# A change to a kernel

A Trainium2 kernel in raw Bass for eight cores. Each change is traced through the code before it is run; then its result is given, and at the end why.

## The inputs

From the reference program:

~~~python
kernel_name = 'mk_seq_preln_d1_jaxref_1024_0b9fb0'
def setup_inputs(seed: int = 0):
    np.random.seed(seed)
    _w = jnp.asarray
    def _L0_attn_setup():
        import jax, jax.numpy as jnp
        import numpy as np
        D_MODEL = 1024
        NUM_HEADS = 16
        HEAD_DIM = D_MODEL // NUM_HEADS
        BATCH = 4
        SEQ = 2048
        def circulant(x, c, b):
            d = c.shape[0]
            y = jnp.fft.irfft(jnp.fft.rfft(x, axis=-1) * jnp.fft.rfft(c), n=d, axis=-1)
            return y + b
        key = jax.random.key(seed)
        ks = jax.random.split(key, 9)
        scale = 1.0 / np.sqrt(D_MODEL)
        inp = {'x': jax.random.normal(ks[0], (BATCH, SEQ, D_MODEL), dtype=jnp.float32), 'wq_c': jax.random.normal(ks[1], (D_MODEL,), dtype=jnp.float32) * scale, 'wq_b': jnp.zeros((D_MODEL,), dtype=jnp.float32), 'wk_c': jax.random.normal(ks[2], (D_MODEL,), dtype=jnp.float32) * scale, 'wk_b': jnp.zeros((D_MODEL,), dtype=jnp.float32), 'wv_c': jax.random.normal(ks[3], (D_MODEL,), dtype=jnp.float32) * scale, 'wv_b': jnp.zeros((D_MODEL,), dtype=jnp.float32), 'wo_c': jax.random.normal(ks[4], (D_MODEL,), dtype=jnp.float32) * scale, 'wo_b': jnp.zeros((D_MODEL,), dtype=jnp.float32)}
        return inp
    _L0_attn_in = _L0_attn_setup()
    def _L0_ffn_setup():
        import jax, jax.numpy as jnp
        import numpy as np
        B, S, D = (1, 2048, 1024)
        E, K, F = (8, 2, 1408)
        NS = 2
        SCALE = 2.5
        def _swiglu_mlp(x, wg, wu, wd):
            return jax.nn.silu(x @ wg) * (x @ wu) @ wd
        key = jax.random.key(seed)
        ks = jax.random.split(key, 8)
        s = 0.02
        return {'hidden_states': jax.random.normal(ks[0], (B, S, D), jnp.float32), 'gate_w': jax.random.normal(ks[1], (E, D), jnp.float32) * s, 'w_gate': jax.random.normal(ks[2], (E, D, F), jnp.float32) * s, 'w_up': jax.random.normal(ks[3], (E, D, F), jnp.float32) * s, 'w_down': jax.random.normal(ks[4], (E, F, D), jnp.float32) * s, 'sw_gate': jax.random.normal(ks[5], (D, F * NS), jnp.float32) * s, 'sw_up': jax.random.normal(ks[6], (D, F * NS), jnp.float32) * s, 'sw_down': jax.random.normal(ks[7], (F * NS, D), jnp.float32) * s}
    _L0_ffn_in = _L0_ffn_setup()
    _d = {
        "L0_attn_x": _L0_attn_in["x"],
        "L0_attn_wq_c": _L0_attn_in["wq_c"],
        "L0_attn_wq_b": _L0_attn_in["wq_b"],
        "L0_attn_wk_c": _L0_attn_in["wk_c"],
        "L0_attn_wk_b": _L0_attn_in["wk_b"],
        "L0_attn_wv_c": _L0_attn_in["wv_c"],
        "L0_attn_wv_b": _L0_attn_in["wv_b"],
        "L0_attn_wo_c": _L0_attn_in["wo_c"],
        "L0_attn_wo_b": _L0_attn_in["wo_b"],
        "L0_ffn_gate_w": _L0_ffn_in["gate_w"],
        "L0_ffn_w_gate": _L0_ffn_in["w_gate"],
        "L0_ffn_w_up": _L0_ffn_in["w_up"],
        "L0_ffn_w_down": _L0_ffn_in["w_down"],
        "L0_ffn_sw_gate": _L0_ffn_in["sw_gate"],
        "L0_ffn_sw_up": _L0_ffn_in["sw_up"],
        "L0_ffn_sw_down": _L0_ffn_in["sw_down"],
    }
    _x0 = _d["L0_attn_x"]
    _d["L0_attn_x"] = jax.random.normal(jax.random.fold_in(jax.random.key(seed), 1), (4, 4096, 1024), dtype=_x0.dtype)
    del _x0
    return _d
~~~

## The kernel

This version passes the check below. Parts that the changes do not touch are left out, as marked.

~~~python
import numpy as np
from contextlib import ExitStack
import concourse.bass as bass
import concourse.mybir as mybir
from concourse.bass_utils import run_bass_kernel_spmd
F32 = mybir.dt.float32
BF16 = mybir.dt.bfloat16
I32 = mybir.dt.int32
AF = mybir.ActivationFunctionType
ALU = mybir.AluOpType
AX = mybir.AxisListType
SEQ, OWN, D = 4096, 2048, 1024
NDT = 8
NH, HD, NPAIR = 16, 64, 8
NTF, NTO = 32, 16
NCH = 4
NKC = 8
E, F, FS = 8, 1408, 2816
EPS = 1e-5
NFT, NFS = 11, 22
BLK = 256
NBLK = OWN * 2 // BLK + E - 1
NSLOT = NBLK * BLK
NPR = (NFT + 1) // 2
UA, UR = 0, 2 * NFS
UB = UR + NPR * NBLK
DA, DR = 0, 16
DB = DR + 4 * NBLK
SPC = 32
SPP = SPC * NCH
NSTEP = SPP * NPAIR
NPT = 6
NQK = NCH + NKC
NJOB = NQK + 8
NMM = NQK * NDT + 32 * NDT
V_COST = 0.32
JOB_STEPS = 120
def mms_through(u):
    cost = (NQK * NDT + 32 * NDT * V_COST) * min(1.0, (u + 1) / JOB_STEPS)
    if cost < NQK * NDT:
        return int(cost)
    return min(NMM, NQK * NDT + int((cost - NQK * NDT) / V_COST + 0.01))
def mm_job(m):
    if m < NQK * NDT:
        return m // NDT, m % NDT
    m -= NQK * NDT
    return NQK + m // (4 * NDT), m % (4 * NDT)
def jobs_through(u):
    m = mms_through(u)
    return m // NDT if m < NQK * NDT else NQK + (m - NQK * NDT) // (4 * NDT)
def oproj_job(T, dh):
    c = T // 4
    return (0, 12, 24, 32)[c] + 2 * (T % 4) + dh
def transpose_job(T):
    c = T // 4
    return (8, 20, 40, 44)[c] + T % 4
def oproj_through(at):
    return max(0, min(64, (64 * (at - 13) + 17) // 18))
def build_program():
    nc = bass.Bass("TRN2", target_bir_lowering=False)
    xf = nc.dram_tensor("xf", [SEQ, D], F32, kind="ExternalInput").ap()
    cq = nc.dram_tensor("cq", [D, D], F32, kind="ExternalInput").ap()
    ck = nc.dram_tensor("ck", [D, D], F32, kind="ExternalInput").ap()
    cv = nc.dram_tensor("cv", [D, D], F32, kind="ExternalInput").ap()
    co = nc.dram_tensor("co", [D, D], F32, kind="ExternalInput").ap()
    bT = nc.dram_tensor("bT", [128, 4 * NDT], F32, kind="ExternalInput").ap()
    bvR = nc.dram_tensor("bvR", [128, D], F32, kind="ExternalInput").ap()
    boR = nc.dram_tensor("boR", [128, D], F32, kind="ExternalInput").ap()
    gwT = nc.dram_tensor("gwT", [D, E], F32, kind="ExternalInput").ap()
    wg = nc.dram_tensor("wg", [E, D, F], F32, kind="ExternalInput").ap()
    wu = nc.dram_tensor("wu", [E, D, F], F32, kind="ExternalInput").ap()
    wd = nc.dram_tensor("wd", [E, F, D], F32, kind="ExternalInput").ap()
    swg = nc.dram_tensor("swg", [D, FS], F32, kind="ExternalInput").ap()
    swu = nc.dram_tensor("swu", [D, FS], F32, kind="ExternalInput").ap()
    swd = nc.dram_tensor("swd", [FS, D], F32, kind="ExternalInput").ap()
    out = nc.dram_tensor("out", [OWN, D], F32, kind="ExternalOutput").ap()
    x1s = nc.dram_tensor("x1s", [NTO, 128, D], F32, kind="Internal").ap()
    wgb = nc.dram_tensor("wgb", [E * 128, NDT * F], BF16, kind="Internal").ap()
    wub = nc.dram_tensor("wub", [E * 128, NDT * F], BF16, kind="Internal").ap()
    wdb = nc.dram_tensor("wdb", [E * 128, NFT * D], BF16, kind="Internal").ap()
    xsd = nc.dram_tensor("xsd", [NSLOT, D], BF16, kind="Internal").ap()
    ysd = nc.dram_tensor("ysd", [NSLOT, D], BF16, kind="Internal").ap()
    xr = xf.rearrange("(t p) d -> t p d", p=128)
    outr = out.rearrange("(t p) d -> t p d", p=128)
    with ExitStack() as ctx:
        En = ctx.enter_context
        def sem(name):
            return En(nc.semaphore(name))
        consts = En(nc.sbuf_tensor("consts", [128, 8], F32))
        C_EPS = consts[:, 0:1]
        C_NHALF = consts[:, 1:2]
        C_M12 = consts[:, 4:5]
        identB = En(nc.sbuf_tensor("identB", [128, 128], BF16))
        umat = En(nc.sbuf_tensor("umat", [128, 128], BF16))
        ones = En(nc.sbuf_tensor("ones", [128, 128], BF16))
        biasT = En(nc.sbuf_tensor("biasT", [128, 4 * NDT], F32))
        bv_sb = En(nc.sbuf_tensor("bv_sb", [128, D], F32))
        gw_sb = En(nc.sbuf_tensor("gw_sb", [128, NDT, E], BF16))
        m_ssq = En(nc.sbuf_tensor("m_ssq", [128, NTF], F32))
        m_rstd = En(nc.sbuf_tensor("m_rstd", [128, NTF], F32))
        bst = En(nc.sbuf_tensor("bst", [128, NTF, 12], F32))
        m_mv = En(nc.sbuf_tensor("m_mv", [128, NTF, 2], F32))
        m_negms = En(nc.sbuf_tensor("m_negms", [128, NTF], F32))
        gs_sb = En(nc.sbuf_tensor("gs_sb", [128, 2, 512], BF16))
        tab = En(nc.sbuf_tensor("tab", [128, 441], F32))
# ... lines 106 to 110 left out
        widx = En(nc.sbuf_tensor("widx", [128, NBLK], I32))
        sloti = En(nc.sbuf_tensor("sloti", [128, 2, NTO], I32))
        rt_w1 = En(nc.sbuf_tensor("rt_w1", [128, NTO], F32))
        rt_w2 = En(nc.sbuf_tensor("rt_w2", [128, NTO], F32))
        def at(name, shape, dtype, offset):
            return nc.alloc_sbuf_tensor_at(name, shape, dtype, offset=offset)
        OUT_AT, XN_AT, S2_AT, TOP_AT = 28640, 61408, 126944, 212960
        outT = at("outT", [128, NPAIR, OWN], BF16, OUT_AT)
        xnT = at("xnT", [128, NDT, SEQ], BF16, XN_AT)
        xst = at("xst", [128, 8, D], F32, OUT_AT)
        xnst = at("xnst", [128, 4, D], BF16, TOP_AT)
        zt = at("zt", [128, D], BF16, TOP_AT + 8192)
        tabi = at("tabi", [128, 441], I32, TOP_AT + 10240)
        with ExitStack() as c1:
            cc = c1.enter_context
            psT = [cc(nc.psum_tensor(f"psT{i}", [128, D], BF16)) for i in range(2)]
        with ExitStack() as c2:
# ... lines 128 to 134 left out
            PT = at("PT", [128, NPT, 1024], BF16, S2_AT + 61440)
            osb = at("osb", [128, 2, 1024], F32, S2_AT + 73728)
            invl = at("invl", [128, 2, 512], F32, S2_AT + 81920)
            psS = [cc(nc.psum_tensor(f"psS{i}", [128, 1024], F32)) for i in range(2)]
            psO = cc(nc.psum_tensor("psO", [128, 1024], F32))
            psP = [cc(nc.psum_tensor(f"psP{i}", [128, 512], F32)) for i in range(2)]
# ... lines 141 to 144 left out
        E_AT = XN_AT
# ... lines 146 to 150 left out
        SET_AT = [XN_AT + 32768, XN_AT + 32768 + 67584]
# ... lines 152 to 154 left out
        WS_AT = [S2_AT, SET_AT[1]]
# ... lines 156 to 158 left out
        WD_AT = [[SET_AT[0], S2_AT + 61440], [SET_AT[0], SET_AT[0] + 22528]]
# ... lines 160 to 163 left out
        C_AT = SET_AT[0] + 45056
# ... lines 165 to 167 left out
        R_AT = SET_AT[0] + 22528
# ... lines 169 to 185 left out
        with ExitStack() as c5:
            cc = c5.enter_context
            psGU = [cc(nc.psum_tensor(f"psGU{i}", [128, 512], F32)) for i in range(4)]
            psD = [cc(nc.psum_tensor(f"psD{i}", [128, 512], F32)) for i in range(2)]
            psX = [cc(nc.psum_tensor(f"psX{i}", [128, 512], F32)) for i in range(2)]
        psXb = [psX[i][:].bitcast(BF16) for i in range(2)]
        s_init = sem("init")
        s_const = sem("const")
        s_bias, s_gw, s_bv = sem("bias"), sem("gw"), sem("bv")
        s_xA = [sem(f"xA{i}") for i in range(8)]
        s_bn, s_mv, s_astat, s_neg = sem("bn"), sem("mv"), sem("astat"), sem("neg")
        s_xn, s_xnTp, s_xnTe = sem("xn"), sem("xnTp"), sem("xnTe")
        s_qk0, s_v0, s_qk0E, s_v0E = sem("qk0"), sem("v0"), sem("qk0E"), sem("v0E")
        s_wq = [sem(f"wq{i}") for i in range(2)]
        s_wk = [sem(f"wk{i}") for i in range(2)]
        s_wv = [sem(f"wv{i}") for i in range(2)]
        s_proj, s_projE = sem("proj"), sem("projE")
        s_qk, s_exp, s_pv, s_pvA = sem("qk"), sem("exp"), sem("pv"), sem("pvA")
        s_cpA, s_cpB, s_rec, s_norm = sem("cpA"), sem("cpB"), sem("rec"), sem("norm")
        s_wo, s_bo, s_stg, s_z, s_tab = sem("wo"), sem("bo"), sem("stg"), sem("z"), sem("tab")
        s_xo = [sem(f"xo{i}") for i in range(2)]
        s_xb, s_job, s_jobE = sem("xb"), sem("job"), sem("jobE")
        s_x1st = [sem(f"x1st{i}") for i in range(2)]
        s_bn2, s_mv2, s_rs2, s_neg2, s_xn2 = sem("bn2"), sem("mv2"), sem("rs2"), sem("neg2"), sem("xn2")
# ... lines 210 to 231 left out
        N_NORM = 2 * NCH * NPAIR
        def ws_level(h, q):
            return 16 * (q // 2 + 1 + h * (6 - q % 2))
        def sync_program(sp):
            for t in range(NTF):
# ... lines 237 to 243 left out
            def load_xo(c):
                sp.dma_start(out=xo[c % 2][:],
                             in_=xr[4 * c:4 * c + 4].rearrange("t p d -> p t d")).then_inc(s_xo[c % 2], 16)
            sp.wait_ge(s_proj, NJOB * (NPAIR - 1))
            sp.wait_ge(s_z, 16)
            load_xo(0)
# ... lines 250 to 261 left out
            def load_x1a(d):
                sp.dma_start(out=x1a[:, d % 4, :],
                             in_=x1s[d % 8, :, (d // 8) * 512:(d // 8 + 1) * 512]).then_inc(s_x1aL[d % 4], 16)
            def load_xs(j):
                sp.dma_start(out=xsN[j % 2][:],
                             in_=xsd[BLK * j:BLK * (j + 1), :].rearrange("(s p) d -> p s d", p=128)
                             ).then_inc(s_xs[j % 2], 16)
# ... lines 269 to 294 left out
            def load_ob(T):
                sp.dma_start(out=obuf[:, T % 3, :], in_=x1s[T]).then_inc(s_obL[T % 3], 16)
# ... lines 297 to 310 left out
            sp.wait_ge(s_obS[2], 32)
            sp.wait_ge(s_oB, 256)
        def gpsimd_program(gp):
            gp.memset(consts[:, 0:1], EPS)
            gp.memset(consts[:, 1:2], -0.5)
            gp.memset(consts[:, 2:3], 1.0 / D)
            gp.memset(consts[:, 4:5], -12.0)
            gp.memset(identB[:], 0.0).then_inc(s_init, 1)
            gp.wait_ge(s_init, 1)
            gp.affine_select(out=identB[:], in_=identB[:], compare_op=ALU.not_equal, fill=1.0,
                             base=0, pattern=[[-1, 128]], channel_multiplier=1).then_inc(s_init, 1)
            def load_pair(p):
                b, cols = p % 2, slice(128 * p, 128 * (p + 1))
                gp.dma_start(out=ckp[b][:], in_=ck.rearrange("(t p) n -> p t n", p=128)[:, :, cols]
                             ).then_inc(s_wk[b], 16)
                gp.dma_start(out=cvp[b][:], in_=cv.rearrange("(t p) n -> p t n", p=128)[:, :, cols]
                             ).then_inc(s_wv[b], 16)
                gp.dma_start(out=cqp[b][:], in_=cq.rearrange("(t p) n -> p t n", p=128)[:, :, cols]
                             ).then_inc(s_wq[b], 16)
            gp.dma_start(out=biasT[:], in_=bT).then_inc(s_bias, 16)
# ... lines 331 to 336 left out
            gp.memset(ones[:], 1.0)
            gp.memset(Vp[0][:, :, 64:128], 1.0).then_inc(s_const, 1)
            gp.memset(Vp[1][:, :, 64:128], 1.0).then_inc(s_const, 1)
            gp.dma_start(out=gw_sb[:], in_=gwT.rearrange("(t p) e -> p t e", p=128)).then_inc(s_gw, 16)
            gp.memset(zt[:], 0.0)
# ... lines 342 to 352 left out
            def stage(e):
                rows = slice(128 * e, 128 * (e + 1))
                gp.dma_start(out=wgb[rows, :].rearrange("p (t f) -> p t f", f=F),
                             in_=wg[e].rearrange("(t p) f -> p t f", p=128)).then_inc(s_stg, 16)
                gp.dma_start(out=wub[rows, :].rearrange("p (t f) -> p t f", f=F),
                             in_=wu[e].rearrange("(t p) f -> p t f", p=128)).then_inc(s_stg, 16)
                gp.dma_start(out=wdb[rows, :].rearrange("p (t d) -> p t d", d=D),
                             in_=wd[e].rearrange("(t p) d -> p t d", p=128)).then_inc(s_stg, 16)
            gp.wait_ge(s_xn, NTF - 4)
            load_pair(1)
            for p in range(2, NPAIR):
                if p == 2:
                    gp.wait_ge(s_qk0, NQK)
                    gp.wait_ge(s_v0, 8)
                else:
                    gp.wait_ge(s_proj, NJOB * (p - 2))
                load_pair(p)
                for e in ((0,), (1,), (2,), (3, 4), (5,), (6, 7))[p - 2]:
                    stage(e)
            def load_ws(h, q):
                cols = slice(256 * q, 256 * (q + 1))
                gp.dma_start(out=wgS[h][q % 2][:], in_=swg.rearrange("(t p) f -> p t f", p=128)[:, :, cols]
                             ).then_inc(s_wgS[q % 2], 16)
                gp.dma_start(out=wuS[h][q % 2][:], in_=swu.rearrange("(t p) f -> p t f", p=128)[:, :, cols]
                             ).then_inc(s_wuS[q % 2], 16)
            def load_wdS(h, dh):
                gp.dma_start(out=wdS[h][dh][:],
                             in_=swd.rearrange("(t p) d -> p t d", p=128)[:, :, dh * 512:(dh + 1) * 512]
                             ).then_inc(s_wdS[dh], 16)
            gp.wait_ge(s_proj, NJOB * (NPAIR - 1))
            gp.wait_ge(s_projE, NJOB * (NPAIR - 1))
            gp.dma_start(out=bv_sb[:], in_=boR).then_inc(s_bo, 16)
            gp.dma_start(out=co_sb[:], in_=co.rearrange("(t p) n -> p t n", p=128)).then_inc(s_wo, 16)
            gp.wait_ge(s_pv, SPP * (NPAIR - 1))
            load_ws(0, 0)
            load_ws(0, 1)
# ... lines 389 to 395 left out
            def scatter(i):
                T, k = i // 2, i % 2
                gp.indirect_dma_start(out=xsd[:, :],
                                      out_offset=bass.IndirectOffsetOnAxis(ap=sloti[:, k, T:T + 1], axis=0),
                                      in_=xn2n[:, T, :], in_offset=None).then_inc(s_sc, 16)
# ... lines 401 to 418 left out
            def gather_w(dst, src, j):
                return gp.indirect_dma_start(out=dst[:], out_offset=None, in_=src[:, :],
                                             in_offset=bass.IndirectOffsetOnAxis(ap=widx[:, j:j + 1], axis=0))
# ... lines 422 to 452 left out
            for q in range(2, NFT):
                gp.wait_ge(s_gu, 2 * (UB + 4 * (q - 1)))
                load_ws(1, q)
                for n in range(2 * (q - 2), min(NTO, 2 * (q - 1))):
                    T = (n + 8) % NTO
# ... lines 458 to 465 left out
        def tensor_program(pe):
            pe.wait_ge(s_init, 2)
            def project_first(n):
                pe.wait_ge(s_xnTe, 4 * (n + 1))
                if n == 0:
                    pe.wait_ge(s_wk[0], 16)
                    pe.wait_ge(s_wv[0], 16)
                    pe.wait_ge(s_wq[0], 16)
                i = n + min(n, NCH)
                for j, w in ((i, ckp[0]), (i + 1, cqp[0])):
                    if j == i + 1 and n >= NCH:
                        break
                    if j >= 2:
                        pe.wait_ge(s_qk0E, j - 1)
                    for dt in range(NDT):
                        mm = pe.matmul(psP[j % 2][:], w[:, dt, :], xnT[:, dt, n * 512:(n + 1) * 512],
                                       start=(dt == 0), stop=(dt == NDT - 1))
                    mm.then_inc(s_qk0, 1)
                if n >= 2:
                    pe.wait_ge(s_v0E, n - 1)
                for k in range(4):
                    for dt in range(NDT):
                        mm = pe.matmul(psO[:, (n % 2) * 512 + k * 128:(n % 2) * 512 + (k + 1) * 128],
                                       xnT[:, dt, (4 * n + k) * 128:(4 * n + k + 1) * 128],
                                       cvp[0][:, dt, :], start=(dt == 0), stop=(dt == NDT - 1))
                mm.then_inc(s_v0, 1)
            for t in range(NTF):
# ... lines 493 to 496 left out
                    mm = pe.transpose(psT[t % 2][:, dt * 128:(dt + 1) * 128],
                                      xnst[:, t % 4, dt * 128:(dt + 1) * 128], identB[:])
                mm.then_inc(s_xnTp, 1)
                if t >= 5 and t % 4 == 1:
                    project_first((t - 5) // 4)
            project_first(NKC - 1)
            def project(p, m):
                j, i = mm_job(m)
                b, pj = p % 2, psP[j % 2]
                q = NJOB * (p - 1) + j
                if m == 0:
                    pe.wait_ge(s_wq[b], 16 * (p // 2 + 1))
                    pe.wait_ge(s_wk[b], 16 * (p // 2 + 1))
                    pe.wait_ge(s_wv[b], 16 * (p // 2 + 1))
                if i == 0 and q >= 2:
                    pe.wait_ge(s_projE, q - 1)
                if j < NQK:
                    w, n = (cqp[b], j) if j < NCH else (ckp[b], j - NCH)
                    mm = pe.matmul(pj[:], w[:, i, :], xnT[:, i, n * 512:(n + 1) * 512],
                                   start=(i == 0), stop=(i == NDT - 1))
                else:
                    k, dt = i // NDT, i % NDT
                    kt = 4 * (j - NQK) + k
                    mm = pe.matmul(pj[:, k * 128:(k + 1) * 128], xnT[:, dt, kt * 128:(kt + 1) * 128],
                                   cvp[b][:, dt, :], start=(dt == 0), stop=(dt == NDT - 1))
                if i == (NDT if j < NQK else 4 * NDT) - 1:
                    mm.then_inc(s_proj, 1)
            def scores(g):
                p, u = g // SPP, g % SPP
                c, kt, b = u // SPC, u % SPC, p % 2
                if u == 0 and p == 0:
                    pe.wait_ge(s_qk0E, NQK)
                    pe.wait_ge(s_v0E, 8)
                elif u == 0:
                    pe.wait_ge(s_projE, NJOB * p)
                if g >= 2:
                    pe.wait_ge(s_exp, g - 1)
                for h in range(2):
                    rows = slice(64 * h, 64 * (h + 1))
                    mm = pe.matmul(psS[g % 2][:, h * 512:(h + 1) * 512],
                                   KTp[b][rows, kt * 128:(kt + 1) * 128],
                                   QTp[b][rows, c * 512:(c + 1) * 512],
                                   start=True, stop=True, tile_position=(64 * h, 0))
                mm.then_inc(s_qk, 1)
            def values(g):
                k, kt, b = g // SPC, g % SPC, (g // SPP) % 2
                pe.wait_ge(s_exp, g + 1)
                if kt == 0 and k:
                    pe.wait_ge(s_cpA, k)
                mm = pe.matmul(psO[:, 0:512], Vp[b][:, kt, 0:128], PT[:, g % NPT, 0:512],
                               start=(kt == 0), stop=(kt == SPC - 1))
                if kt == SPC - 1:
                    mm.then_inc(s_pvA, 1)
                if kt == 0 and k:
                    pe.wait_ge(s_cpB, k)
                pe.matmul(psO[:, 512:1024], Vp[b][:, kt, 64:192], PT[:, g % NPT, 512:1024],
                          start=(kt == 0), stop=(kt == SPC - 1)).then_inc(s_pv, 1)
            def oproj(c, m):
                T, dh, dt = 4 * c + m // 16, m // 8 % 2, m % 8
                n = oproj_job(T, dh)
                if m == 0:
                    pe.wait_ge(s_norm, 2 * (NCH * (NPAIR - 1) + c + 1))
                    pe.wait_ge(s_wo, 16)
                if dt == 0:
                    if n < 2:
                        pe.wait_ge(s_projE, NJOB * (NPAIR - 1))
                    else:
                        pe.wait_ge(s_jobE, n - 1)
                mm = pe.matmul(psX[n % 2][:], outT[:, dt, T * 128:(T + 1) * 128],
                               co_sb[:, dt, dh * 512:(dh + 1) * 512],
                               start=(dt == 0), stop=(dt == NDT - 1))
                if dt == NDT - 1:
                    mm.then_inc(s_job, 1)
            def turn(T):
                n = transpose_job(T)
                pe.wait_ge(s_xn2, T + 1)
                pe.wait_ge(s_jobE, n - 1)
                for dt in range(NDT):
                    mm = pe.transpose(psXb[n % 2][:, dt * 128:(dt + 1) * 128],
                                      xn2n[:, T, dt * 128:(dt + 1) * 128], identB[:])
                mm.then_inc(s_job, 1)
            scores(0)
            scores(1)
            for g in range(NSTEP):
                if g + 2 < NSTEP:
                    scores(g + 2)
                if g:
                    values(g - 1)
                p, u = g // SPP, g % SPP
                if p + 1 < NPAIR:
                    for m in range(mms_through(u - 1) if u else 0, mms_through(u)):
                        project(p + 1, m)
                else:
                    k, at = u // SPC, u % SPC
                    if k >= 2 and at in (8, 10, 12, 13):
                        turn(4 * (k - 2) + (8, 10, 12, 13).index(at))
                    if k >= 1:
                        for m in range(oproj_through(at - 1), oproj_through(at)):
                            oproj(k - 1, m)
            values(NSTEP - 1)
            def shared_unit(h, i):
                u, ft, ch = (UA, UB)[h] + i, i // 2, 2 * h + i % 2
                q, col = ft // 2, (ft % 2) * 128
                pg, pu = psGU[(2 * u) % 4], psGU[(2 * u + 1) % 4]
                if i % 4 == 0:
                    pe.wait_ge(s_wgS[q % 2], ws_level(h, q))
                    pe.wait_ge(s_wuS[q % 2], ws_level(h, q))
                if u >= 2:
                    pe.wait_ge(s_silu, u - 1)
                for dt in range(NDT):
                    mm = pe.matmul(pg[:], wgS[h][q % 2][:, dt, col:col + 128],
                                   xn2T[:, dt, ch * 512:(ch + 1) * 512],
                                   start=(dt == 0), stop=(dt == NDT - 1))
                mm.then_inc(s_gu, 1)
                if u >= 2:
                    pe.wait_ge(s_prod, u - 1)
                for dt in range(NDT):
                    mm = pe.matmul(pu[:], wuS[h][q % 2][:, dt, col:col + 128],
                                   xn2T[:, dt, ch * 512:(ch + 1) * 512],
                                   start=(dt == 0), stop=(dt == NDT - 1))
                mm.then_inc(s_gu, 1)
            def shared_down(h, d, T, dh):
                n = (DA, DB)[h] + d
                if d == 0:
                    pe.wait_ge(s_prod, (UA, UB)[h] + 2 * NFS)
                if h and d < 2:
                    pe.wait_ge(s_ydE, 4 * NBLK - 1 + d)
                elif h or d >= 2:
                    pe.wait_ge(s_dnE, 16 * h + d - 1)
                pe.wait_ge(s_wdS[dh], 16 * (h + 1))
# ... lines 627 to 630 left out
            def turn_slots(j):
                pe.wait_ge(s_xs[j % 2], 16 * (j // 2 + 1))
                for s in range(2):
                    if j:
                        pe.wait_ge(s_xsE, 2 * j - 1 + s)
                    for dt in range(NDT):
                        mm = pe.transpose(psXb[s][:, dt * 128:(dt + 1) * 128],
                                          xsN[j % 2][:, s, dt * 128:(dt + 1) * 128], identB[:])
                    mm.then_inc(s_xsP, 1)
# ... lines 640 to 660 left out
            def routed_down(j):
# ... lines 662 to 664 left out
                for s in range(2):
                    for dh in range(2):
# ... lines 667 to 675 left out
                        mm.then_inc(s_dn, 1)
            pe.wait_ge(s_exp, NSTEP)
            pe.wait_ge(s_jobE, 24)
            for i in range(2 * NFS):
# ... lines 680 to 706 left out
            for d in range(16):
                if d < 2:
                    pe.wait_ge(s_cpA, NCH * NPAIR)
                    pe.wait_ge(s_cpB, NCH * NPAIR)
                shared_down(0, d, d % 8, d // 8)
            for j in range(NBLK):
# ... lines 713 to 721 left out
        def scalar_program(act):
            act.wait_ge(s_init, 1)
            for t in range(NTF + 4):
                if t < NTF:
                    act.wait_ge(s_mv, t + 1)
                    act.activation(m_ssq[:, t:t + 1], m_mv[:, t, 1:2], AF.Ln, bias=C_EPS).then_inc(s_astat, 1)
                    act.wait_ge(s_astat, 2 * t + 1)
                    act.activation(m_rstd[:, t:t + 1], m_ssq[:, t:t + 1], AF.Exp,
                                   scale=-0.5).then_inc(s_astat, 1)
                if 1 <= t <= NTF:
                    n = t - 1
                    act.wait_ge(s_neg, n + 1)
                    if n >= 4:
                        act.wait_ge(s_xnTp, n - 3)
                    act.activation(xnst[:, n % 4, :], xst[:, n % 8, :], AF.Identity,
                                   bias=m_negms[:, n:n + 1], scale=m_rstd[:, n:n + 1]).then_inc(s_xn, 1)
                if t >= 9 and t % 4 == 1 or t == NTF + 3:
                    n = min((t - 9) // 4, NKC - 1) if t < NTF + 3 else NKC - 1
                    i = n + min(n, NCH)
                    if n == 0:
                        act.wait_ge(s_bias, 16)
                    act.wait_ge(s_qk0, i + 1)
                    act.activation(KTp[0][:, n * 512:(n + 1) * 512], psP[i % 2][:], AF.Identity,
                                   bias=biasT[:, NDT:NDT + 1]).then_inc(s_qk0E, 1)
                    if n < NCH:
                        act.wait_ge(s_qk0, i + 2)
                        act.activation(QTp[0][:, n * 512:(n + 1) * 512], psP[(i + 1) % 2][:], AF.Identity,
                                       bias=biasT[:, 0:1]).then_inc(s_qk0E, 1)
            def rstd2(c):
                act.wait_ge(s_mv2, 4 * c + 4)
                act.activation(m_ssq[:, 4 * c:4 * c + 4], m_mv[:, 4 * c:4 * c + 4, 1], AF.Ln,
                               bias=C_EPS).then_inc(s_rs2, 1)
                act.wait_ge(s_rs2, 2 * c + 1)
                act.activation(m_rstd[:, 4 * c:4 * c + 4], m_ssq[:, 4 * c:4 * c + 4], AF.Exp,
                               scale=-0.5).then_inc(s_rs2, 1)
            for g in range(NSTEP):
                act.wait_ge(s_qk, g + 1)
                if g >= NPT:
                    act.wait_ge(s_pv, g - NPT + 1)
                act.activation(PT[:, g % NPT, :], psS[g % 2][:], AF.Exp, bias=C_M12,
                               scale=0.125).then_inc(s_exp, 1)
                if g >= NSTEP - SPP:
                    k, at = g % SPP // SPC, g % SPC
                    if k >= 2 and at == 4:
                        rstd2(k - 2)
            rstd2(2)
            def silu(u, w):
                act.wait_ge(s_gu, 2 * u + 1)
                if u >= 2:
                    act.wait_ge(s_prod, u - 1)
                act.activation(gs_sb[:, u % 2, 0:w], psGU[(2 * u) % 4][:, 0:w], AF.Silu).then_inc(s_silu, 1)
            for i in range(2 * NFS):
                silu(UA + i, 512)
                if i == 5:
                    rstd2(3)
                if i == 13:
                    act.wait_ge(s_rt, 15)
                    act.activation(rt_d[:], rt_d[:], AF.Exp).then_inc(s_art, 1)
                    act.activation(rt_e2[:], rt_e2[:], AF.Exp).then_inc(s_art, 1)
            for j in range(NBLK):
                for i in range(NPR):
                    silu(UR + NPR * j + i, BLK * min(2, NFT - 2 * i))
                for s in range(2):
                    if j:
                        act.wait_ge(s_ys[s], 16 * j)
                    for dh in range(2):
                        n = DR + 4 * j + 2 * s + dh
                        act.wait_ge(s_dn, n + 1)
                        act.activation(yb[s][:, dh * 512:(dh + 1) * 512], psD[n % 2][:],
                                       AF.Copy).then_inc(s_ydE, 1)
            for i in range(2 * NFS):
                silu(UB + i, 512)
        def vector_program(dve):
            def stats(t):
                dve.wait_ge(s_xA[t % 8], 16 * (t // 8 + 1))
                dve.bn_stats(bst[:, t, 0:6], xst[:, t % 8, 0:512])
                dve.bn_stats(bst[:, t, 6:12], xst[:, t % 8, 512:1024]).then_inc(s_bn, 1)
            def v_out(b, p, kt, pv):
                v = Vp[b][:, kt:kt + 4, :].rearrange("p k (a b) -> p k a b", b=64)[:, :, 0:3:2, :]
                y, bb = bass.broadcast_tensor_aps(
                    pv.rearrange("p (k a b) -> p k a b", k=4, b=64),
                    bv_sb[:, p * 128:(p + 1) * 128].rearrange("p (k a b) -> p k a b", k=1, b=64))
                return dve.tensor_tensor(v, y, bb, ALU.add)
            for t in range(NTF + 4):
                if t < NTF:
# ... lines 807 to 815 left out
                if 3 <= t < NTF + 3:
                    n = t - 3
                    dve.wait_ge(s_xnTp, n + 1)
                    dve.tensor_copy(xnT[:, :, n * 128:(n + 1) * 128],
                                    psT[n % 2][:].rearrange("p (dt c) -> p dt c", c=128)).then_inc(s_xnTe, 1)
                if t >= 11 and t % 4 == 3:
                    n = (t - 11) // 4
                    if n == 0:
                        dve.wait_ge(s_bv, 16)
                    dve.wait_ge(s_v0, n + 1)
                    v_out(0, 0, 4 * n, psO[:, (n % 2) * 512:(n % 2 + 1) * 512]).then_inc(s_v0E, 1)
            dve.wait_ge(s_v0, NKC)
            v_out(0, 0, 4 * NKC - 4, psO[:, 512:1024]).then_inc(s_v0E, 1)
            def project_out(p, j):
                b, pj = p % 2, psP[j % 2]
                dve.wait_ge(s_proj, NJOB * (p - 1) + j + 1)
                if j < NCH:
                    if j == 0 and p >= 2:
                        dve.wait_ge(s_qk, SPP * (p - 1))
                    dve.tensor_scalar(QTp[b][:, j * 512:(j + 1) * 512], pj[:],
                                      biasT[:, p:p + 1], None, ALU.add).then_inc(s_projE, 1)
                elif j < NQK:
                    n = j - NCH
                    dve.tensor_scalar(KTp[b][:, n * 512:(n + 1) * 512], pj[:],
                                      biasT[:, NDT + p:NDT + p + 1], None, ALU.add).then_inc(s_projE, 1)
                else:
                    kt = 4 * (j - NQK)
                    if j == NQK and p >= 2:
                        dve.wait_ge(s_pv, SPP * (p - 1))
                    v_out(b, p, kt, pj[:]).then_inc(s_projE, 1)
            def copy_out(k):
                if k >= 2:
                    dve.wait_ge(s_norm, 2 * (k - 1))
                dve.wait_ge(s_pvA, k + 1)
                dve.tensor_copy(osb[:, k % 2, 0:512], psO[:, 0:512]).then_inc(s_cpA, 1)
                dve.wait_ge(s_pv, SPC * (k + 1))
                dve.tensor_copy(osb[:, k % 2, 512:1024], psO[:, 512:1024]).then_inc(s_cpB, 1)
            def invert(k, h):
                o, d = slice(64 * h, 64 * h + 64), slice(64 - 64 * h, 128 - 64 * h)
                if k >= 2:
                    dve.wait_ge(s_norm, 2 * (k - 1))
                dve.wait_ge(s_cpB if h else s_cpA, k + 1)
                dve.reciprocal(invl[o, k % 2, :], osb[d, k % 2, h * 512:(h + 1) * 512]).then_inc(s_rec, 1)
            def normalize(k, h):
                o, q = slice(64 * h, 64 * h + 64), slice((k % NCH) * 512, (k % NCH + 1) * 512)
                dve.wait_ge(s_rec, 2 * k + h + 1)
                dve.tensor_tensor(outT[o, k // NCH, q], osb[o, k % 2, h * 512:(h + 1) * 512],
                                  invl[o, k % 2, :], ALU.mult).then_inc(s_norm, 1)
            def oproj_out(T, dh):
                n, c = oproj_job(T, dh), T // 4
                xt = xo[c % 2][:, T % 4, dh * 512:(dh + 1) * 512]
                if dh == 0:
                    dve.wait_ge(s_xb, T + 1)
                dve.wait_ge(s_job, n + 1)
                dve.tensor_tensor(xt, xt, psX[n % 2][:], ALU.add).then_inc(s_jobE, 1)
                dve.wait_ge(s_jobE, n + 1)
                dve.bn_stats(bst[:, T, 6 * dh:6 * dh + 6], xt).then_inc(s_bn2, 1)
                if dh:
                    dve.wait_ge(s_bn2, 2 * T + 2)
                    dve.bn_aggr(m_mv[:, T, :], bst[:, T, :]).then_inc(s_mv2, 1)
            def norm2(T):
                c = T // 4
                if T % 4 == 0:
                    f = slice(4 * c, 4 * c + 4)
                    dve.wait_ge(s_rs2, 2 * c + 2)
                    dve.scalar_tensor_tensor(m_negms[:, f], m_mv[:, f, 0], -1.0, m_rstd[:, f],
                                             ALU.mult, ALU.mult).then_inc(s_neg2, 1)
                    dve.wait_ge(s_neg2, c + 1)
                dve.tensor_scalar(xn2n[:, T, :], xo[c % 2][:, T % 4, :], m_rstd[:, T:T + 1],
                                  m_negms[:, T:T + 1], ALU.mult, ALU.add).then_inc(s_xn2, 1)
            def turn_out(T):
                n = transpose_job(T)
                dve.wait_ge(s_job, n + 1)
                dve.tensor_copy(xn2T[:, :, T * 128:(T + 1) * 128],
                                psXb[n % 2].rearrange("p (dt c2) -> p dt c2", c2=128)).then_inc(s_jobE, 1)
            def shared_prod(h, i):
                u, ft, cols = (UA, UB)[h] + i, i // 2, slice((i % 2) * 512, (i % 2 + 1) * 512)
                dve.wait_ge(s_gu, 2 * u + 2)
                dve.wait_ge(s_silu, u + 1)
                dve.tensor_tensor(prodS[h][:, ft, cols], psGU[(2 * u + 1) % 4][:], gs_sb[:, u % 2, :],
                                  ALU.mult).then_inc(s_prod, 1)
            def routed_prod(j, i):
                u, w = UR + NPR * j + i, BLK * min(2, NFT - 2 * i)
                if i == 0 and j >= 2:
                    dve.wait_ge(s_dn, DR + 4 * (j - 1))
                dve.wait_ge(s_gu, 2 * u + 2)
                dve.wait_ge(s_silu, u + 1)
                p2 = prodR[j % 2][:].rearrange("p f s -> p (f s)")
                dve.tensor_tensor(p2[:, 512 * i:512 * i + w], psGU[(2 * u + 1) % 4][:, 0:w],
                                  gs_sb[:, u % 2, 0:w], ALU.mult).then_inc(s_prod, 1)
            def turn_slots_out(j):
                for s in range(2):
                    if j >= 2 and s == 0:
                        dve.wait_ge(s_gu, 2 * (UR + NPR * (j - 1)))
                    dve.wait_ge(s_xsP, 2 * j + s + 1)
                    dve.tensor_copy(xsT[j % 2][:, :, s * 128:(s + 1) * 128],
                                    psXb[s].rearrange("p (dt c2) -> p dt c2", c2=128)).then_inc(s_xsE, 1)
            def combine(n):
                T = (n + 8) % NTO
# ... lines 915 to 926 left out
            def per_tile(v):
                return v.rearrange("p (t o) -> p t o", o=1).broadcast_to([128, NTO, E])
# ... lines 929 to 962 left out
            def route_slots():
# ... lines 964 to 996 left out
                dve.wait_ge(s_rt, 29)
                dve.tensor_scalar(rt_eb[:], rt_eb[:], float(E - 1), 128.0, ALU.min, ALU.mult).then_inc(s_rt, 1)
                dve.wait_ge(s_rt, 30)
                dve.tensor_scalar(widx[:], rt_eb[:], t_pcol, None, ALU.add).then_inc(s_widx, 1)
# ... lines 1001 to 1007 left out
                dve.wait_ge(s_rt, 33)
                dve.reciprocal(rt_w1[:], rt_w1[:]).then_inc(s_rt, 1)
                dve.wait_ge(s_rt, 34)
                dve.tensor_scalar(rt_w1[:], rt_w1[:], 2.5, None, ALU.mult).then_inc(s_rt, 1)
# ... lines 1012 to 1015 left out
            dve.wait_ge(s_const, 3)
            for g in range(NSTEP + 16):
                p, u, k, at = g // SPP, g % SPP, g // SPC - 1, g % SPC
                if k >= 0 and at == 0:
                    copy_out(k)
                if p + 1 < NPAIR:
                    for j in range(jobs_through(u - 1) if u else 0, jobs_through(u)):
                        project_out(p + 1, j)
                if k >= 0 and at in (3, 8):
                    invert(k, 0 if at == 3 else 1)
                if k >= 0 and at in (5, 10):
                    normalize(k, 0 if at == 5 else 1)
                if NSTEP - SPP <= g < NSTEP:
                    c = u // SPC
                    if c >= 2 and at in (5, 6, 7, 9):
                        norm2(4 * (c - 2) + (5, 6, 7, 9).index(at))
                    if c >= 2 and at in (8, 10, 12, 13):
                        turn_out(4 * (c - 2) + (8, 10, 12, 13).index(at))
                    if c >= 1:
                        for m in range(oproj_through(at - 1) // 8, oproj_through(at) // 8):
                            oproj_out(4 * (c - 1) + m // 2, m % 2)
                if g >= NSTEP:
                    if at == 4:
                        shared_prod(0, 0)
# ... lines 1040 to 1091 left out
def _circulant(c):
    c = np.asarray(c, np.float32)
    idx = (np.arange(D)[None, :] - np.arange(D)[:, None]) % D
    return np.ascontiguousarray(c[idx])
def _biasT(b):
    return np.ascontiguousarray(np.asarray(b, np.float32).reshape(NDT, 128).T)
# ... lines 1098 to 1122 left out
    for core in range(8):
# ... lines 1124 to 1131 left out
def kernel(**inputs):
    nc = build_program()
    in_maps = make_inputs(inputs)
    res = run_bass_kernel_spmd(nc, in_maps, core_ids=list(range(8)))
    y = np.empty((4, SEQ, D), np.float32)
    for core in range(8):
        b, h = core // 2, core % 2
        y[b, h * OWN:(h + 1) * OWN] = res.results[core]["out"]
    return y
~~~

## The check

Each version is built for the chip and then run in the instruction-level simulator with its race detector on. The run must end, and the outputs must be finite and agree with the reference within bounds. A version can fail by a data race, a semaphore race, a deadlock, NaN or inf, wrong values, a read of memory that it has not written, or a refusal by the build. The simulator fills memory that was never written with NaN and refuses most reads of bytes that still belong to an earlier tile. The race detector takes semaphore waits and drains, with what follows from them, as order. Queue order serves between TensorE's matmuls and transposes, except in the row-tile case below; on another engine it does not order a compute instruction's write after an earlier compute instruction's read, whatever the distance. It also counts as data races, when nothing orders them, two engines on one PSUM bank and 32-partition quadrant, reads included; two matmuls from different row tiles of one tiling mode into one bank and quadrant; and two Pool instructions in which different Q7 cores both read or both write the same 16 partitions, the cores being counted from each operand's start partition. A wait on an engine's compute instruction covers its earlier compute instructions. Most reads of SBUF or PSUM bytes last written under another tensor's name are refused, padding included.

## Change 1, to the kernel above

~~~diff
--- before.py
+++ after.py
@@ -32,22 +32,21 @@
 NPT = 6
 NQK = NCH + NKC
 NJOB = NQK + 8
-NMM = NQK * NDT + 32 * NDT
-V_COST = 0.32
-JOB_STEPS = 120
-def mms_through(u):
-    cost = (NQK * NDT + 32 * NDT * V_COST) * min(1.0, (u + 1) / JOB_STEPS)
-    if cost < NQK * NDT:
-        return int(cost)
-    return min(NMM, NQK * NDT + int((cost - NQK * NDT) / V_COST + 0.01))
-def mm_job(m):
-    if m < NQK * NDT:
-        return m // NDT, m % NDT
-    m -= NQK * NDT
-    return NQK + m // (4 * NDT), m % (4 * NDT)
-def jobs_through(u):
-    m = mms_through(u)
-    return m // NDT if m < NQK * NDT else NQK + (m - NQK * NDT) // (4 * NDT)
+NGRP = NJOB // 2
+GRP_STEPS, GRP_WORK = 12, 11
+def group_slots(q):
+    return 2 * NDT if 2 * q < NQK else 8 * NDT
+def slots_at(u):
+    q, i = u // GRP_STEPS, u % GRP_STEPS
+    if q >= NGRP or i >= GRP_WORK:
+        return q, range(0)
+    n, f = group_slots(q) // 2, (GRP_WORK + 1) // 2
+    if i < f:
+        return q, range(n * i // f, n * (i + 1) // f)
+    return q, range(n + n * (i - f) // (GRP_WORK - f), n + n * (i + 1 - f) // (GRP_WORK - f))
+def jobs_at(u):
+    q, i = u // GRP_STEPS, u % GRP_STEPS
+    return (2 * q, 2 * q + 1) if q < NGRP and i == GRP_WORK - 1 else ()
 def oproj_job(T, dh):
     c = T // 4
     return (0, 12, 24, 32)[c] + 2 * (T % 4) + dh
@@ -89,7 +88,6 @@
         consts = En(nc.sbuf_tensor("consts", [128, 8], F32))
         C_EPS = consts[:, 0:1]
         C_NHALF = consts[:, 1:2]
-        C_M12 = consts[:, 4:5]
         identB = En(nc.sbuf_tensor("identB", [128, 128], BF16))
         umat = En(nc.sbuf_tensor("umat", [128, 128], BF16))
         ones = En(nc.sbuf_tensor("ones", [128, 128], BF16))
@@ -200,7 +198,8 @@
         s_wk = [sem(f"wk{i}") for i in range(2)]
         s_wv = [sem(f"wv{i}") for i in range(2)]
         s_proj, s_projE = sem("proj"), sem("projE")
-        s_qk, s_exp, s_pv, s_pvA = sem("qk"), sem("exp"), sem("pv"), sem("pvA")
+        s_qk, s_exp, s_pv = sem("qk"), sem("exp"), sem("pv")
+        s_pvH, s_projH = sem("pvH"), sem("projH")
         s_cpA, s_cpB, s_rec, s_norm = sem("cpA"), sem("cpB"), sem("rec"), sem("norm")
         s_wo, s_bo, s_stg, s_z, s_tab = sem("wo"), sem("bo"), sem("stg"), sem("z"), sem("tab")
         s_xo = [sem(f"xo{i}") for i in range(2)]
@@ -314,7 +313,6 @@
             gp.memset(consts[:, 0:1], EPS)
             gp.memset(consts[:, 1:2], -0.5)
             gp.memset(consts[:, 2:3], 1.0 / D)
-            gp.memset(consts[:, 4:5], -12.0)
             gp.memset(identB[:], 0.0).then_inc(s_init, 1)
             gp.wait_ge(s_init, 1)
             gp.affine_select(out=identB[:], in_=identB[:], compare_op=ALU.not_equal, fill=1.0,
@@ -500,27 +498,35 @@
                 if t >= 5 and t % 4 == 1:
                     project_first((t - 5) // 4)
             project_first(NKC - 1)
-            def project(p, m):
-                j, i = mm_job(m)
-                b, pj = p % 2, psP[j % 2]
-                q = NJOB * (p - 1) + j
-                if m == 0:
+            def project(p, q, m):
+                n, b = group_slots(q), p % 2
+                ph, i = 2 * m // n, m % (n // 2)
+                if m == 0 and q == 0:
                     pe.wait_ge(s_wq[b], 16 * (p // 2 + 1))
                     pe.wait_ge(s_wk[b], 16 * (p // 2 + 1))
                     pe.wait_ge(s_wv[b], 16 * (p // 2 + 1))
-                if i == 0 and q >= 2:
-                    pe.wait_ge(s_projE, q - 1)
-                if j < NQK:
-                    w, n = (cqp[b], j) if j < NCH else (ckp[b], j - NCH)
-                    mm = pe.matmul(pj[:], w[:, i, :], xnT[:, i, n * 512:(n + 1) * 512],
-                                   start=(i == 0), stop=(i == NDT - 1))
-                else:
-                    k, dt = i // NDT, i % NDT
-                    kt = 4 * (j - NQK) + k
-                    mm = pe.matmul(pj[:, k * 128:(k + 1) * 128], xnT[:, dt, kt * 128:(kt + 1) * 128],
-                                   cvp[b][:, dt, :], start=(dt == 0), stop=(dt == NDT - 1))
-                if i == (NDT if j < NQK else 4 * NDT) - 1:
-                    mm.then_inc(s_proj, 1)
+                if m == 0 and (p > 1 or q):
+                    pe.wait_ge(s_projE, NJOB * (p - 1) + 2 * q)
+                if m == n // 2:
+                    pe.wait_ge(s_projH, NGRP * (p - 1) + q + 1)
+                for half in ((0, 1), (1, 0))[ph]:
+                    o, j = 64 * half, 2 * q + (half ^ ph)
+                    rows, pj = slice(o, o + 64), psP[half ^ ph]
+                    if j < NQK:
+                        w, t, dt = (cqp[b], j, i) if j < NCH else (ckp[b], j - NCH, i)
+                        mm = pe.matmul(pj[:], w[rows, dt, :], xnT[rows, dt, t * 512:(t + 1) * 512],
+                                       start=(ph == 0 and dt == 0), stop=(ph == 1 and dt == NDT - 1),
+                                       tile_position=(o, 0))
+                    else:
+                        k, dt = i // NDT, i % NDT
+                        kt = 4 * (j - NQK) + k
+                        mm = pe.matmul(pj[:, k * 128:(k + 1) * 128], xnT[rows, dt, kt * 128:(kt + 1) * 128],
+                                       cvp[b][rows, dt, :], start=(ph == 0 and i == 0),
+                                       stop=(ph == 1 and i == n // 2 - 1), tile_position=(o, 0))
+                    if m == n - 1:
+                        mm.then_inc(s_proj, 1)
+                if m == n // 2 - 1:
+                    mm.then_inc(s_projH, 1)
             def scores(g):
                 p, u = g // SPP, g % SPP
                 c, kt, b = u // SPC, u % SPC, p % 2
@@ -538,19 +544,22 @@
                                    QTp[b][rows, c * 512:(c + 1) * 512],
                                    start=True, stop=True, tile_position=(64 * h, 0))
                 mm.then_inc(s_qk, 1)
-            def values(g):
+            def values(g, second):
                 k, kt, b = g // SPC, g % SPC, (g // SPP) % 2
-                pe.wait_ge(s_exp, g + 1)
-                if kt == 0 and k:
-                    pe.wait_ge(s_cpA, k)
-                mm = pe.matmul(psO[:, 0:512], Vp[b][:, kt, 0:128], PT[:, g % NPT, 0:512],
-                               start=(kt == 0), stop=(kt == SPC - 1))
-                if kt == SPC - 1:
-                    mm.then_inc(s_pvA, 1)
-                if kt == 0 and k:
-                    pe.wait_ge(s_cpB, k)
-                pe.matmul(psO[:, 512:1024], Vp[b][:, kt, 64:192], PT[:, g % NPT, 512:1024],
-                          start=(kt == 0), stop=(kt == SPC - 1)).then_inc(s_pv, 1)
+                if not second:
+                    pe.wait_ge(s_exp, g + 1)
+                    if kt == 0 and k:
+                        pe.wait_ge(s_cpA, k)
+                        pe.wait_ge(s_cpB, k)
+                else:
+                    pe.wait_ge(s_pvH, g + 1)
+                for half in ((1, 0) if second else (0, 1)):
+                    head = (half + second + kt) % 2
+                    rows, o = slice(64 * half, 64 * half + 64), 512 * head
+                    mm = pe.matmul(psO[:, o:o + 512], Vp[b][rows, kt, 64 * head:64 * head + 128],
+                                   PT[rows, g % NPT, o:o + 512], start=(kt == 0 and not second),
+                                   stop=(kt == SPC - 1 and second), tile_position=(64 * half, 0))
+                mm.then_inc(s_pv if second else s_pvH, 1)
             def oproj(c, m):
                 T, dh, dt = 4 * c + m // 16, m // 8 % 2, m % 8
                 n = oproj_job(T, dh)
@@ -578,14 +587,26 @@
             scores(0)
             scores(1)
             for g in range(NSTEP):
+                p, u = g // SPP, g % SPP
+                q, slots = slots_at(u)
+                first = g % SPC == 1
+                if g and not first:
+                    values(g - 1, False)
                 if g + 2 < NSTEP:
                     scores(g + 2)
+                if first:
+                    if p + 1 < NPAIR:
+                        for m in slots[:-1]:
+                            project(p + 1, q, m)
+                    values(g - 1, False)
+                    if p + 1 < NPAIR:
+                        for m in slots[-1:]:
+                            project(p + 1, q, m)
                 if g:
-                    values(g - 1)
-                p, u = g // SPP, g % SPP
+                    values(g - 1, True)
                 if p + 1 < NPAIR:
-                    for m in range(mms_through(u - 1) if u else 0, mms_through(u)):
-                        project(p + 1, m)
+                    for m in (() if first else slots):
+                        project(p + 1, q, m)
                 else:
                     k, at = u // SPC, u % SPC
                     if k >= 2 and at in (8, 10, 12, 13):
@@ -593,7 +614,8 @@
                     if k >= 1:
                         for m in range(oproj_through(at - 1), oproj_through(at)):
                             oproj(k - 1, m)
-            values(NSTEP - 1)
+            values(NSTEP - 1, False)
+            values(NSTEP - 1, True)
             def shared_unit(h, i):
                 u, ft, ch = (UA, UB)[h] + i, i // 2, 2 * h + i % 2
                 q, col = ft // 2, (ft % 2) * 128
@@ -758,7 +780,7 @@
                 act.wait_ge(s_qk, g + 1)
                 if g >= NPT:
                     act.wait_ge(s_pv, g - NPT + 1)
-                act.activation(PT[:, g % NPT, :], psS[g % 2][:], AF.Exp, bias=C_M12,
+                act.activation(PT[:, g % NPT, :], psS[g % 2][:], AF.Exp, bias=-12.0,
                                scale=0.125).then_inc(s_exp, 1)
                 if g >= NSTEP - SPP:
                     k, at = g % SPP // SPC, g % SPC
@@ -828,7 +850,7 @@
             v_out(0, 0, 4 * NKC - 4, psO[:, 512:1024]).then_inc(s_v0E, 1)
             def project_out(p, j):
                 b, pj = p % 2, psP[j % 2]
-                dve.wait_ge(s_proj, NJOB * (p - 1) + j + 1)
+                dve.wait_ge(s_proj, NJOB * (p - 1) + j // 2 * 2 + 2)
                 if j < NCH:
                     if j == 0 and p >= 2:
                         dve.wait_ge(s_qk, SPP * (p - 1))
@@ -846,19 +868,19 @@
             def copy_out(k):
                 if k >= 2:
                     dve.wait_ge(s_norm, 2 * (k - 1))
-                dve.wait_ge(s_pvA, k + 1)
+                dve.wait_ge(s_pv, SPC * (k + 1))
                 dve.tensor_copy(osb[:, k % 2, 0:512], psO[:, 0:512]).then_inc(s_cpA, 1)
-                dve.wait_ge(s_pv, SPC * (k + 1))
                 dve.tensor_copy(osb[:, k % 2, 512:1024], psO[:, 512:1024]).then_inc(s_cpB, 1)
-            def invert(k, h):
+            def invert(k, h, i):
                 o, d = slice(64 * h, 64 * h + 64), slice(64 - 64 * h, 128 - 64 * h)
                 if k >= 2:
                     dve.wait_ge(s_norm, 2 * (k - 1))
                 dve.wait_ge(s_cpB if h else s_cpA, k + 1)
-                dve.reciprocal(invl[o, k % 2, :], osb[d, k % 2, h * 512:(h + 1) * 512]).then_inc(s_rec, 1)
+                dve.reciprocal(invl[o, k % 2, 128 * i:128 * (i + 1)],
+                               osb[d, k % 2, h * 512 + 128 * i:h * 512 + 128 * (i + 1)]).then_inc(s_rec, 1)
             def normalize(k, h):
                 o, q = slice(64 * h, 64 * h + 64), slice((k % NCH) * 512, (k % NCH + 1) * 512)
-                dve.wait_ge(s_rec, 2 * k + h + 1)
+                dve.wait_ge(s_rec, 8 * k + 4 * h + 4)
                 dve.tensor_tensor(outT[o, k // NCH, q], osb[o, k % 2, h * 512:(h + 1) * 512],
                                   invl[o, k % 2, :], ALU.mult).then_inc(s_norm, 1)
             def oproj_out(T, dh):
@@ -1019,12 +1041,12 @@
                 if k >= 0 and at == 0:
                     copy_out(k)
                 if p + 1 < NPAIR:
-                    for j in range(jobs_through(u - 1) if u else 0, jobs_through(u)):
+                    for j in jobs_at(u):
                         project_out(p + 1, j)
-                if k >= 0 and at in (3, 8):
-                    invert(k, 0 if at == 3 else 1)
-                if k >= 0 and at in (5, 10):
-                    normalize(k, 0 if at == 5 else 1)
+                if k >= 0 and 2 <= at < 10:
+                    invert(k, (at - 2) // 4, (at - 2) % 4)
+                if k >= 0 and at in (7, 11):
+                    normalize(k, 0 if at == 7 else 1)
                 if NSTEP - SPP <= g < NSTEP:
                     c = u // SPC
                     if c >= 2 and at in (5, 6, 7, 9):
~~~

### Trace

1. Hunks in diff order.
- The schedule helpers become `group_slots`, `slots_at` and `jobs_at`: 10 groups of two jobs, 12 steps each, 11 of them working.
- `C_M12` and its memset go. `s_pvA` goes; `s_pvH` and `s_projH` are new.
- `project` splits K=128 into row tiles 0 and 64, swapping `psP` banks between phases.
- `values` splits likewise over the two `psO` banks. The PE loop is reordered.
- The Exp takes `bias=-12.0`.
- `project_out` waits on an even `s_proj`. `copy_out` waits once on `s_pv`. `invert` is cut into quarters, with new `s_rec` levels in `normalize`.

2. Do the slots cover every matmul once? For QK groups (q 0..5) `group_slots` is 16, so n=8 and f=6. Trips i=0..5 give 0:1, 1:2, 2:4, 4:5, 5:6, 6:8. Trips 6..10 give 8:9, 9:11, 11:12, 12:14, 14:16. For V groups (q 6..9) n=32, and the same formulas end at 32 and 64. Group 9 ends at u=118; u=120..127 give q=10 and `range(0)`. `NGRP` = 10 matches NJOB=20. Coverage is complete.

3. Is each projection sum whole? In phase 0, half 0 puts rows 0:64 of job 2q in `psP[0]`, and half 1 puts rows 64:128 of job 2q+1 in `psP[1]`. In phase 1, half 1 has `half ^ ph` = 0, so rows 64:128 of job 2q go to `psP[0]`; half 0 completes `psP[1]`. Every dt appears in both phases. Operand row bases and `tile_position=(o, 0)` agree, in the form `scores` uses.

4. V groups set `start` only at `i == 0`. Could the other three 128-column regions add to stale data? The Trainium skill's PSUM page says a first matmul clears the bits of the whole bank over the quadrants it writes, and a later matmul without the flag overwrites where the bit is clear. All 128 output partitions are covered, so k=1..3 overwrite at dt=0 and accumulate afterwards. Phase 1 never starts, so phase 0's sums remain. A start for each k in phase 1 would have destroyed them; none is given.

5. Do two row tiles meet in one `psP` bank? Phase 0's last slot increments `s_projH` on its second matmul. Phase 1 waits `NGRP * (p - 1) + q + 1`: 1 for the first group, 16 for p=2, q=5. That covers earlier matmuls. Across groups the row tile of a bank changes from 64 to 0, but `pe.wait_ge(s_projE, NJOB * (p - 1) + 2 * q)` requires both evacuations, which themselves wait for phase 1. At p=1, q=0 the wait is skipped; `scores(0)` has already waited on `s_qk0E` 12 and `s_v0E` 8. Closed.

6. `s_proj` rises by two in the last slot, once per half. `project_out` waits `NJOB * (p - 1) + j // 2 * 2 + 2`: both jobs of the first group wait for 2, and the last group of p=1 for 20. Totals at pair boundaries stay multiples of 20, so the weight reloads at `NJOB * (p - 2)` still follow all reads. DVE keeps `s_qk` before Q at j=0 and `s_pv` before V at j=12, which protect the old double-buffered QTp, KTp and Vp.

7. The `psO` row tiles. At kt=0, first pass: rows 0 go to bank 0, rows 64 to bank 1. Second: rows 64 to bank 0, rows 0 to bank 1, after `s_pvH` at g+1. At kt=1, first: rows 0 to bank 1, rows 64 to bank 0. Each bank's next writer therefore has the row tile of its last writer; the only changes of row tile fall across the `s_pvH` wait. At kt=31 the second pass leaves rows 64 in bank 1 and rows 0 in bank 0, and the next kt=0 uses those same tiles. Each head gets both key halves; start occurs once per bank and stop on the second pass. Closed.

8. Reads of `psO` and PT. `copy_out` waits `SPC * (k + 1)` on `s_pv`, incremented by the last second-pass matmul; for k=0 that is 32. A new kt=0 waits for both `s_cpA` and `s_cpB` before either bank is written. The PT overwrite waits `g - NPT + 1` completed second passes, which also cover the first passes. The removed `s_pvA` wait is replaced by this stronger one.

9. Can the loop lock? At g=33 PE issues scores and project slots 12 before `values(32)`, then slot 13. `values` needs copy_out(0), at DVE step 32, which needs values(31) finished at PE step 32. DVE's project work through step 32 needs only slots through that step. On ordinary step g, first values waits exp(g-1); scores(g+2) waits exp(g), whose scores were issued at g-2. The next pair's first scores, at u=126, need project_out at u=118. No cycle appears.

10. Quarter inverses: at=2..5 for head 0, 6..9 for head 1. `normalize` at 7 waits 8k+4, and at 11 waits 8k+8. For k=0 these are 4 and 8; for k=31, 252 and 256. Four 128-column pieces fill all 512. `osb` and `invl` reuse still requires `s_norm` 2(k-1). The oproj work begins at at=14, after the normalisation at 11; the final pass has 16 tail steps, so at=11 runs. The left-out DVE tail and PE lines 680-706 hide how the final oproj mixes with shared products, so that order is not judged.

11. Is `bias=-12.0` defined? The former tensor's memset and its only printed use disappear together. The Trainium skill's ScalarE page allows scale and bias as immediates. Its value is unchanged, so exp(0.125x-12) is unchanged. Whether this builder accepts a nonzero float bias for Exp is not settled by a printed line; that is the remaining build risk.

12. No fault follows from the printed changes. The riskiest access is the second-pass `psO` matmul from the other row tile; `pe.wait_ge(s_pvH, g + 1)` closes it, and alternating kt parity closes the next boundary. The residual risks are the float bias in the builder and the hidden tail order. The forecast is a pass.

Verdict before the run: it passes the check (chance of passing: 77 in 100).

### Result

The version passed the check. It also gave the right result on a Trainium2 chip.

## Why change 1 passed

A near version failed with a data race:

~~~text
PsumBankConflict: PSUM bank conflict (core 0): PE WRITE(psO) and the earlier PE WRITE(psO) both use PSUM bank 4, partitions 0-31, and nothing orders them: the earlier instruction is PE instruction #619 and engine PE is only synchronized with PE instructions through #612. PSUM collision: two Tensor Engine matmuls from different row tiles (stationary operands at SBUF partitions 0 and 64, tiling mode 64x128) write the same PSUM bank quadrant (partitions 0-127 and 0-127) without ordering. The PE array runs different row tiles of one tiling mode concurrently; on trn2 this is NRT error 1004 (PSUM_COLLISION) at 4 or more fp32 columns per matmul and silently wrong sums at 1-2 columns.
[cut]
~~~

From that version to this one (the hunks that bear on the fault; 3 others are left out):

~~~diff
--- before.py
+++ after.py
@@ -198,4 +200,5 @@
         s_proj, s_projE = sem("proj"), sem("projE")
         s_qk, s_exp, s_pv = sem("qk"), sem("exp"), sem("pv")
+        s_pvH, s_projH = sem("pvH"), sem("projH")
         s_cpA, s_cpB, s_rec, s_norm = sem("cpA"), sem("cpB"), sem("rec"), sem("norm")
         s_wo, s_bo, s_stg, s_z, s_tab = sem("wo"), sem("bo"), sem("stg"), sem("z"), sem("tab")
@@ -545,4 +552,6 @@
                         pe.wait_ge(s_cpA, k)
                         pe.wait_ge(s_cpB, k)
+                else:
+                    pe.wait_ge(s_pvH, g + 1)
                 for half in ((1, 0) if second else (0, 1)):
                     head = (half + second + kt) % 2
@@ -551,6 +560,5 @@
                                    PT[rows, g % NPT, o:o + 512], start=(kt == 0 and not second),
                                    stop=(kt == SPC - 1 and second), tile_position=(64 * half, 0))
-                if second:
-                    mm.then_inc(s_pv, 1)
+                mm.then_inc(s_pv if second else s_pvH, 1)
             def oproj(c, m):
                 T, dh, dt = 4 * c + m // 16, m // 8 % 2, m % 8
~~~

The riskiest point is `values`: the second pass sends each `psO` bank a matmul from the other row tile. At kt=0, rows 0:64 write bank 0 of `psO` first, and rows 64:128 write it second.

The rule comes from the message and a skill page: matmuls from different row tiles of one tiling mode must not write one PSUM bank and quadrant unordered, and TensorE queue order does not serve there.

`pe.wait_ge(s_pvH, g + 1)` supplies the order. The first pass increments `s_pvH` on its last matmul, and that completion covers the other one. The parity in `head = (half + second + kt) % 2` then lets the next first pass reuse each bank's last row tile. The next kt=0 waits on `s_cpA` and `s_cpB`.

The near version lacked that wait and increment. Its message names two `psO` writes from partitions 0 and 64, and the earlier one is PE instruction #619, past the #612 through which PE was synchronized. Only `values` writes `psO` in 64-row tiles, so both are its matmuls, likely the first and the second pass of one step. In the original kernel each `values` matmul used all 128 rows, so no row tiles met in `psO`.

The projection has the same hazard on `psP`, closed by `s_projH` between the phases of a group and by `s_projE` between groups. A start for each `k`, as the original kernel's V jobs had, would also have cleared the bits of earlier columns' partial sums; that effect was not run.

The trace in hindsight. The forecast was right. Step 7 decided it, with step 5 for `psP` and step 4 for the accumulation flags. One detail of step 5 holds for one bank only: between groups the row tile of `psP[0]` changes from 64 to 0, but that of `psP[1]` changes from 0 to 64; the `s_projE` wait covers both. Recounted: the second half-slots of a QK group run 8 to 16, group 9 ends at u=118, `s_projH` is 16 for p=2, q=5, and `s_rec` reaches 252 and 256 at k=31. Step 11 left the float bias as a guess about the builder; the pass shows it is accepted, and the chip result agrees. Step 10 left the hidden tail order unjudged; the pass settles that no fault was detected there.

To carry over. When a full-K accumulation is split into row tiles that share a PSUM bank, check for a completion wait or an explicit drain at every change of row tile on that bank, and for a single start per bank when column regions share it and their partial sums are open together.
